# A change to a kernel

A Trainium2 kernel in raw Bass. Each change is traced through the code before it is run; then its result is given, and at the end why.

## The inputs

From the reference program:

~~~python
kernel_name = 'mk_conv_seq_d2_conv_nhwc128_r2_6e53fd'
~~~

The reference program's inputs, by name, type and shape:

~~~text
x: float32 [1, 256, 256, 64]
L0_conv_mask: float32 [1, 256, 256]
L0_conv_ln_w: float32 [64]
L0_conv_ln_b: float32 [64]
L0_conv_W_ap: float32 [64, 64]
L0_conv_b_ap: float32 [64]
L0_conv_W_ag: float32 [64, 64]
L0_conv_b_ag: float32 [64]
L0_conv_W_bp: float32 [64, 64]
L0_conv_b_bp: float32 [64]
L0_conv_W_bg: float32 [64, 64]
L0_conv_b_bg: float32 [64]
L0_conv_W_z: float32 [64, 64]
L0_conv_b_z: float32 [64]
L1_conv_ln1_w: float32 [64]
L1_conv_ln1_b: float32 [64]
L1_conv_left1: float32 [64, 64]
L1_conv_left2: float32 [64, 64]
L1_conv_right1: float32 [64, 64]
L1_conv_right2: float32 [64, 64]
L1_conv_ln2_w: float32 [64]
L1_conv_ln2_b: float32 [64]
L1_conv_out_w: float32 [64, 64]
L1_conv_gate: float32 [64, 64]
~~~

## The kernel

This version passes the check below. Parts that the changes do not touch are left out, as marked.

~~~python
from contextlib import ExitStack
import concourse.bass as bass
from concourse import mybir
F32 = mybir.dt.float32
BF16 = mybir.dt.bfloat16
ALU = mybir.AluOpType
ACT = mybir.ActivationFunctionType
P = 128
C = 64
N = 256
HALVES = N // P
EPS = 1e-5
ROOT_C = C ** 0.5
# ... lines 14 to 16 left out
COLS = 8
STEPS = P // COLS
GRP = 16
GROUPS = P // GRP
CHUNKS = HALVES * GROUPS
CG = 8
GROUPS_C = C // CG
RING = 4
CHUNK_RING = 4
# ... lines 26 to 36 left out
def chunk_of(k):
# ... lines 38 to 41 left out
    elif k < 6 * CHUNKS:
# ... lines 43 to 51 left out
for _k in range(DIRECT, K_END):
    if _k < 4 * CHUNKS:
        LOAD_OF[_k] = _k
    elif _k < 6 * CHUNKS:
# ... lines 56 to 70 left out
P_LAGS = dict(stats=0, root=0, centre=0, norm=1, turn=1, turn_out=2, mix=2, spread=-1,
              gate=1, gate_out=3, scale=3, load=3, residual=4, store=5, gate_load=-3, project=0, gates=1, make=1)
LATE_Z_LAGS = dict(Z_LAGS, turn_x=4, xt=5, col=5, store=6)
LAGS = {
# ... lines 75 to 84 left out
    "p alone": dict(P_LAGS, centre=1, norm=2, turn=2, turn_out=3, mix=3, spread=0, gate=2, gate_out=3, scale=4,
                    load=3, residual=4, store=5),
}
def schedule():
# ... lines 89 to 113 left out
             [128 + 2 * n, 129 + 2 * n], spill=(1, 0, (n - 20) // 3) if n in (20, 23, 26, 29) else None)
    contraction(4, {}, {2 * n: (1, 1, n) for n in range(4)})
    for n in range(STEPS):
        tick("p with chunks", P_BASE + n, [192 + 2 * n, 193 + 2 * n])
    contraction(5)
    for n in range(STEPS):
        tick("p with chunks", P_BASE + STEPS + n, [224 + 2 * n, 225 + 2 * n])
    contraction(6)
    for n in range(STEPS):
        tick("p in contraction", P_BASE + 2 * STEPS + n, unit=(7, n))
    tick("end")
    for n in range(STEPS):
        tick("p alone", P_BASE + 3 * STEPS + n)
    for _ in range(9):
# ... lines 128 to 134 stand in the diff
    steps, halves, of_half = {}, {}, {}
    for t, (phase, m, hs, _, _) in enumerate(TICKS):
        for stage, lag in LAGS.get(phase, {}).items():
            if stage in ("project", "gates", "make"):
                for h in hs:
                    halves.setdefault((stage, t + lag), []).append(h)
                    of_half[(stage, h)] = t + lag
            elif m is not None:
                steps.setdefault((stage, t + lag), []).append(m)
                of_half[(stage, "step", m)] = t + lag
    return steps, halves, of_half
DUE_STEPS, DUE_HALVES, TICK_OF = due_stages()
for _q in range(3):
    _ahead = next(t for t, tick in enumerate(TICKS) if tick[3] == (_q, UNITS - 4))
# ... lines 149 to 186 left out
    groups, before = 0, {}
# ... lines 188 to 211 left out
def triangle_layers(nc, x, mask, ln_w, ln_b, W_ap, b_ap, W_ag, b_ag, W_bp, b_bp, W_bg, b_bg,
# ... lines 213 to 217 left out
    x1_dram = nc.dram_tensor("x1", [N, N, C], F32).ap()
    spill_dram = [nc.dram_tensor(f"spill{n}", [P, HALVES, C, P], F32).ap() for n in range(2)]
    with ExitStack() as ctx:
        def sb(name, shape, dt=F32):
            return ctx.enter_context(nc.sbuf_tensor(name, shape, dt))
        def sem(name):
            return ctx.enter_context(nc.semaphore(name))
# ... lines 225 to 240 left out
        sig = sb("sig", [P, 2, C, COLS])
# ... lines 242 to 256 left out
        ident = sb("ident", [P, P])
# ... lines 258 to 265 left out
        bz_rows = sb("bz_rows", [P, C], BF16)
        ln2 = sb("ln2", [P, 2])
        c_eps = sb("c_eps", [P, COLS])
        minus_half = sb("minus_half", [P, COLS])
        banks = [ctx.enter_context(nc.psum_tensor(f"bank{n}", [P, 2, 512], F32)) for n in range(2)]
        ps_t = ctx.enter_context(nc.psum_tensor("ps_t", [P, COLS // 2, P], F32))
        ps_w = ctx.enter_context(nc.psum_tensor("ps_w", [P, COLS, C], F32))
        newton_p = ps_w[:, 0:2, :].rearrange("p a c -> p (a c)")[:, 0:8 * COLS].rearrange(
            "p (n s t) -> p n s t", n=4, s=2)
        newton_b = banks[0][:, 0, 0:8 * COLS].rearrange("p (n s t) -> p n s t", n=4, s=2)
        ps_x = ctx.enter_context(nc.psum_tensor("ps_x", [P, 2, COLS, P], BF16))
        ps_g = [ps_x[:, n].bitcast(F32).rearrange("p t c -> p (t c)").rearrange(
            "p (t c) -> p t c", c=C) for n in range(2)]
        first_loaded, loaded = sem("first_loaded"), sem("loaded")
# ... lines 280 to 285 stand in the diff
        chunk_landed = [sem(f"chunk_landed{n}") for n in range(CHUNK_RING)]
        gchunk_landed = [sem(f"gchunk_landed{n}") for n in range(2)]
        gate_spread = sem("gate_spread")
        xt_stored = [sem(f"xt_stored{n}") for n in range(2)]
        col_done = sem("col_done")
        col_stored = [sem(f"col_stored{n}") for n in range(4)]
        spilled = [[sem(f"spilled{n}{kh}") for kh in range(HALVES)] for n in range(2)]
        restored = [sem(f"restored{n}") for n in range(GROUPS_C)]
        stats_done, var_done, rooted = sem("stats_done"), sem("var_done"), sem("rooted")
        newton, rooted_z = sem("newton"), sem("rooted_z")
        centred_v, centred_p = sem("centred_v"), sem("centred_p")
        normed, high_done = sem("normed"), sem("high_done")
        low_v, low_p = sem("low_v"), sem("low_p")
        x_turned, xt_done = sem("x_turned"), sem("xt_done")
        projected, gated, made = sem("projected"), sem("gated"), sem("made")
        masked_p, masked_v = sem("masked_p"), sem("masked_v")
        contracted, quad_done = sem("contracted"), sem("quad_done")
        turned, turned_out = sem("turned"), sem("turned_out")
        mixed, added = sem("mixed"), sem("added")
        gate_mm, gate_sig, scaled, summed = (sem("gate_mm"), sem("gate_sig"), sem("scaled"),
                                             sem("summed"))
        def low_by(m):
            if m < 0:
                return low_v, START
            return low_p if low_on_pool(m) else low_v, START + LOWERED[m]
        def centred_by(m):
            if m < 0:
                return centred_v, START
            return centred_p if centre_on_pool(m) else centred_v, START + CENTRED[m]
# ... lines 315 to 321 stand in the diff
            return xc[:, m % 2]
        def root_of(m):
            if by_newton(m):
                return newton_of(newton_pair(m))[:, 2 + m // 2 % 2, m % 2]
            return rstd[:, m % 2]
        scratch = quad[:, :, :].rearrange("p j c -> p (j c)")
        at = [0]
        def temp(rows, width):
            at[0] += width
            assert at[0] <= P * C
            return scratch[0:rows, at[0] - width:at[0]]
        resident = {q: memory.bitcast(BF16).rearrange("p (g j r) -> p g j r", g=GROUPS, j=P)
                    for q, memory in ((0, operand["lhs"][:, 1].rearrange("p c j -> p (c j)")), (2, scratch))}
        cols_staged = [opair[:, :, :].rearrange("p n k -> p (n k)").bitcast(BF16)]
        cols_staged += [staged[:, n] for n in range(STAGED - 1)]
        OWN_STAGED = Z_LATE
        def sig_both(s):
            return sig[:, s].rearrange("p c t -> p (c t)").rearrange("p (o c t) -> p o c t", o=2, c=C)
# ... lines 340 to 343 left out
        sets = [
# ... lines 345 to 348 left out
        raw = [temp(C, C if s[2] is None else 2 * C) for s in sets]
        scaled_w = [temp(C, C if s[2] is None else 2 * C) for s in sets]
        bias_row = [temp(1, 2 * C) if s[3] is not None else None for s in sets]
        norm_w = [temp(C, 1) for _ in range(2)]
        norm_b = [temp(C, 1) for _ in range(2)]
        fold = temp(C, P)
        put_bias = [temp(C, P) for _ in range(2)]
        bz = temp(P, C)
        bz_rest = [temp(P, C) for _ in range(2)]
        bz_part = [temp(P, C // 2).bitcast(BF16) for _ in range(3)]
        prep_ps = [ps_t[:, 0], banks[0][:, 1, 0:2 * C], ps_t[:, 1], ps_t[:, 2], ps_t[:, 3]]
# ... lines 360 to 371 left out
        def set_loads(n):
            dst, wg, wv, bg, bv, layer = sets[n]
            todo = [(raw[n][:, 0:C], wg)]
            if wv is not None:
                todo.append((raw[n][:, C:2 * C], wv))
            if bg is not None:
                todo += [(bias_row[n][:, 0:C], row(bg)), (bias_row[n][:, C:2 * C], row(bv))]
            return todo
        def norm_loads(n):
            w, b = ((ln_w, ln_b), (ln1_w, ln1_b))[n]
            return [(norm_w[n], column(w)), (norm_b[n], column(b))]
        FIRST_SET, OTHER_SETS = 1, (0, 2, 3, 4)
        first_loads = set_loads(FIRST_SET) + norm_loads(0)
        loads = [(mask_kj[:, :, :], mask[0].rearrange("(h p) j -> p h j", p=P))]
        loads += set_loads(0) + norm_loads(1)
        act_loads = set_loads(2) + set_loads(3) + set_loads(4)
        for n, v in enumerate((ln2_w, ln2_b)):
            act_loads += [(ln2[h * C:(h + 1) * C, n:n + 1], column(v)) for h in range(2)]
        act_loads.append((bz, row(b_z).broadcast_to([P, C])))
# ... lines 391 to 398 stand in the diff
            return columns.rearrange("p (j g r) -> p j g r", g=GROUPS, r=GRP)
        block = ctx.enter_context(nc.Block())
        @block.sync
        def _(sp):
            for s in x_stored:
                sp.sem_inc(s, 16)
            def load_x(m):
                kind, rh, ch, c0 = step(m)
                sp.wait_ge(*centred_by(m - RING))
                if m - RING >= X_BASE:
                    sp.wait_ge(x_stored[m % RING], 16 * ((m - RING - X_BASE) // RING + 2))
                if m == P_BASE:
                    for n in range(RING):
                        sp.wait_ge(x_stored[n], 16 * (4 * STEPS // RING + 1))
                src = x1_dram if kind == "p" else x3
                sp.dma_start(xin[:, m % RING], src[rh * P:(rh + 1) * P, ch * P + c0:ch * P + c0 + COLS, :]
                             ).then_inc(x_landed[m % RING], 16)
            def load_chunk(n):
                layer, _, kind, half, group, other = chunk_of(FIRST_OF[n])
                dst, landed = chunk[:, n % CHUNK_RING], chunk_landed[n % CHUNK_RING]
                if n < DIRECT + 2:
                    sp.wait_ge(projected, after(2 * CHUNKS - 1))
                    for b in range(4):
                        sp.wait_ge(col_stored[b], 16 * (Z_LATE - 2 * STEPS) // 4)
                elif n >= DIRECT + CHUNK_RING:
                    sp.wait_ge(projected, after(2 * LAST_OF[ring_before(n)] + 1))
                q = source_of(n)
                if kind == "row":
                    for b in range(2):
                        sp.wait_ge(xt_stored[b], 16 * (rows_through(STEPS * (q + 1) - 1) // 4))
                    sp.dma_start(dst.rearrange("p (g j r) -> p g j r", g=1, r=GRP),
                                 xt_dram[layer][half, :, group:group + 1, other * P:(other + 1) * P, :]
                                 ).then_inc(landed, 16)
                else:
                    for b in range(4):
                        sp.wait_ge(col_stored[b], 16 * STEPS // 4 * (q - 1))
                    sp.dma_start(dst.rearrange("p (j r) -> p j r", r=P),
                                 xcol_dram[other, :, GRP * group:GRP * (group + 1), :]
                                 ).then_inc(landed, 16)
            def load_gate(m):
                _, rh, ch, c0 = step(m)
                w = (m - P_BASE) // 2
                if w == 0:
                    for b in range(2):
                        sp.wait_ge(xt_stored[b], 16 * (rows_through(P_BASE - 1) // 4))
                if w == CHUNKS:
                    sp.wait_ge(projected, after(2 * K_END - 1))
                sp.wait_ge(gate_spread, after(w - 1 if w < CHUNKS else w - 2))
                sp.dma_start(gchunk_of(w).rearrange("p (g j r) -> p g j r", g=GROUPS, r=GRP),
                             xt_dram[1][rh, :, :, ch * P + c0:ch * P + c0 + GRP, :]
                             ).then_inc(gchunk_landed[w % 2], 16)
            def store_x(m):
                _, rh, ch, c0 = step(m)
                sp.wait_ge(added, after(m - X_BASE))
                sp.dma_start(x1_dram[rh * P:(rh + 1) * P, ch * P + c0:ch * P + c0 + COLS, :],
                             xin[:, m % RING]).then_inc(x_stored[m % RING], 16)
            def store_xt(m):
                kind, rh, ch, c0 = step(m)
                pair = m // 2
                sp.wait_ge(xt_done, after(m))
                sp.dma_start(xt_dram[kind == "x"][rh, :, :, ch * P + c0 - COLS:ch * P + c0 + COLS, :],
                             xt[:, pair % 2]).then_inc(xt_stored[pair % 2], 16)
            def store_cols(m):
                _, rh, _, c0 = step(m)
                sp.wait_ge(col_done, after(m))
                sp.dma_start(xcol_dram[rh, :, c0:c0 + COLS, :],
                             col_buffer(m).rearrange("p (j r) -> p j r", r=P)
                             ).then_inc(col_stored[m % 4], 16)
            def store_out(m):
                _, rh, ch, c0 = step(m)
                sp.wait_ge(summed, after(m - P_BASE))
                sp.dma_start(out3[rh * P:(rh + 1) * P, ch * P + c0:ch * P + c0 + COLS, :],
                             xin[:, m % RING]).then_inc(x_stored[m % RING], 16)
            def spill(layer, kh, part):
                if layer == 0:
                    if kh == 0:
                        sp.wait_ge(masked_p, 2 * C // 4 + C // 16 * (part + 1))
                    else:
                        sp.wait_ge(masked_v, UNITS // 4 * (part + 1))
                else:
                    sp.wait_ge(made, after(2 * (NEEDS[4] - (0 if kh else CHUNKS)) - 1))
                cs = slice(C // 4 * part, C // 4 * (part + 1))
                sp.dma_start(spill_dram[layer][:, kh, cs, :],
                             operand["lhs" if layer == 0 else "rhs"][:, kh, cs, :]
                             ).then_inc(spilled[layer][kh], 16)
            def restore(layer, group):
                q = 2 if layer == 0 else 6
                if group == 0:
                    for kh in range(HALVES):
                        sp.wait_ge(spilled[layer][kh], 16 * 4)
                sp.wait_ge(contracted, after(GROUPS_C * q + group))
                cs = slice(CG * group, CG * (group + 1))
                sp.dma_start(operand["lhs" if layer == 0 else "rhs"][:, :, cs, :],
# ... lines 492 to 505 stand in the diff
                    for dst, src in loads_diag:
                        sp.dma_start(dst, src).then_inc(loaded, 16)
                for m in due("keep", t):
                    store_x(m)
                for m in due("store", t, "zx"):
                    if m % 2 and by_rows(m):
                        store_xt(m)
                    if 2 * STEPS <= m < X_BASE:
                        store_cols(m)
                for m in due("store", t, "p"):
                    store_out(m)
                for n in LOADS_AT.get(t, []):
                    load_chunk(n)
# ... lines 519 to 526 left out
            for n in range(RING):
                sp.wait_ge(x_stored[n], 16 * (1 + 8 * STEPS // RING))
        @block.gpsimd
        def _(pool):
# ... lines 531 to 533 left out
            g.memset(ident[:, :], 0.0).then_inc(idents, 1)
# ... lines 535 to 538 left out
            g.memset(c_eps[:, :], C * EPS).then_inc(idents, 1)
            g.memset(ones_b[:, :], 1.0)
            pool.wait_ge(idents, 2)
            g.affine_select(out=ident[:, :], in_=ident[:, :], compare_op=ALU.not_equal, fill=1.0,
                            base=0, pattern=[[-1, P]], channel_multiplier=1).then_inc(idents, 1)
            chain = [0]
            def link(ins):
                chain[0] += 1
                ins.then_inc(prep_p, 1)
                pool.wait_ge(prep_p, chain[0])
            g.memset(fold, 0.0)
            for put in put_bias:
                g.memset(put, 0.0)
            link(g.memset(bz_rows[:, :], 0.0))
            pool.wait_ge(idents, 3)
            for h in range(2):
                last = g.tensor_scalar(fold[:, h * C + 1:(h + 1) * C], ident[0:C, 1:C], ROOT_C, None, ALU.mult)
            link(last)
# ... lines 557 to 577 stand in the diff
                g.tensor_tensor(part, part, table[:, kh, 0:P].unsqueeze(1).broadcast_to([P, 4, P]),
                                ALU.mult).then_inc(masked_p, 1)
            def root(m):
                if m - 2 >= X_BASE:
                    pool.wait_ge(normed, after(m - 2))
                pool.wait_ge(stats_done, after(m))
                g.tensor_tensor(var[:, m % 2], stats[:, m % 4, :, 2], c_eps[:, :], ALU.add).then_inc(var_done, 1)
                pool.wait_ge(var_done, after(m - X_BASE))
                g.tensor_tensor(rstd[:, m % 2], var[:, m % 2], minus_half[:, :], ALU.pow
                                ).then_inc(rooted, 1)
            def centre(m):
                kind, _, _, c0 = step(m)
                h = m % 2
                pool.wait_ge(stats_done, after(m))
# ... lines 592 to 595 left out
                if m >= LAST_BASE:
                    g.tensor_tensor(xc[:, h].rearrange("p t (g c) -> p t g c", c=CG), quadrant(7)[:, c0:c0 + COLS],
                                    stats[:, m % 4, :, 1:2].unsqueeze(3).broadcast_to([P, COLS, GROUPS_C, CG]),
                                    ALU.subtract).then_inc(centred_p, 1)
                    return
                src, lo = (quadrant(4)[:, c0:c0 + COLS], 0) if kind == "p" else (xin[:, m % RING], 1)
                g.tensor_tensor(xc[:, h, :, lo:], src[:, :, lo:],
                                stats[:, m % 4, :, 1:2].broadcast_to([P, COLS, C - lo]),
                                ALU.subtract).then_inc(centred_p, 1)
            def low(m):
                h = m % 2
                pool.wait_ge(high_done, after(m))
                g.tensor_tensor(split[:, h, :, 1, 1:], xc[:, h, :, 1:], split[:, h, :, 0, 1:],
                                ALU.subtract).then_inc(low_p, 1)
            def add_residual(m):
                pool.wait_ge(scaled, after(m - P_BASE))
                pool.wait_ge(x_landed[m % RING], 16 * (m // RING + 1))
                g.tensor_tensor(xin[:, m % RING], xin[:, m % RING], gt[:, m % 2], ALU.add
                                ).then_inc(summed, 1)
            for t in range(T_END):
                for m in due("low", t):
                    if low_on_pool(m):
                        low(m)
                for n in pool_masks_at(t):
                    mask_operand(n)
                for m in due("centre", t):
                    if centre_on_pool(m):
# ... lines 623 to 630 stand in the diff
        @block.scalar
        def _(act):
            a = nc.scalar
# ... lines 634 to 642 stand in the diff
                a.activation(put_bias[0][:, 0:1], norm_b[0], ACT.Copy)
                a.activation(scaled_w[FIRST_SET], raw[FIRST_SET], ACT.Copy, scale=norm_w[0]).then_inc(prep_a, 1)
# ... lines 645 to 668 stand in the diff
                act.wait_ge(made, after(h - 2))
                if together(h):
                    v = banks[s][:, :, :].rearrange("p b (t o c) -> p o c (b t)", o=2, c=2 * C)
                    a.activation(sig_both(s), v[:, :, 0:C, :], ACT.Sigmoid).then_inc(gated, 1)
                    return
                v = banks[s][:, :, :].rearrange("p b (t c) -> p c (b t)", c=2 * C)
                a.activation(sig[:, s], v[:, 0:C, :], ACT.Sigmoid).then_inc(gated, 1)
            def high(m):
                h = m % 2
                act.wait_ge(normed, after(m))
                act.wait_ge(x_turned, after(m - 2))
                a.activation(split[:, h, :, 0, 1:], normed_of(m)[:, :, 1:], ACT.Copy
                             ).then_inc(high_done, 1)
            def turn_out(m):
                o = m - X_BASE
                act.wait_ge(turned, after(o))
                act.wait_ge(mixed, after(o - pairs_of_buffers(m)))
                if o == 0:
                    act.wait_ge(col_stored[OWN_STAGED % 4], 16 * STEPS // 2)
                if m == PAIRED:
                    act.wait_ge(masked_v, 3 * UNITS)
                if m < P_BASE:
                    a.activation(opair_of(m), ps_t[:, :, :], ACT.Copy).then_inc(turned_out, 1)
                else:
                    a.activation(opair_of(m), ps_t[:, :, :], ACT.Identity, scale=ln2[:, 0:1],
                                 bias=ln2[:, 1:2]).then_inc(turned_out, 1)
            def xt_out(m):
                h, pair, q, c0 = m % 2, m // 2, m // STEPS, step(m)[3]
# ... lines 697 to 703 stand in the diff
                    dst = xt[:, pair % 2, :, COLS * h:COLS * (h + 1), :]
                    if n >= 2:
                        act.wait_ge(xt_stored[pair % 2], 16 * (n // 2))
                a.activation(dst.rearrange("p g j r -> p j g r"),
                             ps_x[:, h].rearrange("p j (g r) -> p j g r", r=GRP), ACT.Copy
                             ).then_inc(xt_done, 1)
            def col_out(m):
                act.wait_ge(x_turned, after(m))
                if m >= OWN_STAGED:
                    if m - STAGED >= OWN_STAGED:
                        act.wait_ge(col_stored[m % 4], 16 * ((m - STAGED - 2 * STEPS) // 4 + 1))
                elif m - 4 >= 2 * STEPS:
                    act.wait_ge(col_stored[m % 4], 16 * ((m - 4 - 2 * STEPS) // 4 + 1))
                else:
                    act.wait_ge(projected, after(m - 4))
                a.activation(col_buffer(m).rearrange("p (j r) -> p j r", r=P), ps_x[:, m % 2], ACT.Copy
                             ).then_inc(col_done, 1)
            def gate_out(m):
# ... lines 722 to 726 left out
                a.activation(gt[:, h], ps_g[h], ACT.Sigmoid).then_inc(gate_sig, 1)
            def spread_gate(m):
# ... lines 729 to 733 left out
                a.activation(by_vector(gspread[w % 2]), by_group(gchunk_of(w)), ACT.Copy).then_inc(gate_spread, 1)
            def fill_quadrant(e):
# ... lines 736 to 742 left out
                src = banks[n % 2][:, :, :].rearrange("p b (c j) -> p (b c) j", j=P)
                if q == 3:
                    dst = quadrant(3)[:, n * CG:(n + 1) * CG]
                    src = src.rearrange("p c (n b) -> p c b n", b=2)
                else:
                    dst = quadrant(7)[:, :, n] if q == 7 else quadrant(q)[:, :, n * CG:(n + 1) * CG]
                    src = src.rearrange("p c j -> p j c")
                a.activation(dst, src, ACT.Copy).then_inc(quad_done, 1)
            for t in range(T_END):
# ... lines 752 to 756 left out
                for m in due("turn_out", t):
                    if m >= LAST_BASE:
                        turn_out(m)
                for m in due("gate_out", t):
                    gate_out(m)
                if unit and unit[1] % 2 and unit[0] not in VECTOR_MASKS:
                    fill_quadrant(GROUPS_C * unit[0] + unit[1] // 2)
                for m in due("col", t):
                    col_out(m)
                for h in due_halves("gates", t):
                    gates(h)
                for m in due("high", t):
                    high(m)
                if t == 0:
# ... lines 771 to 781 stand in the diff
                        turn_out(m)
                for m in due("spread", t):
                    if m % 2 == 0:
                        spread_gate(m)
        @block.vector
        def _(dve):
            v = nc.vector
            for s in (stats_done, rooted_z, centred_v, normed, low_v, made, added, scaled):
                dve.sem_inc(s, START)
            for h in range(2):
                v.memset(split[:, h, :, 0, 0:1], 1.0)
                v.memset(split[:, h, :, 1, 0:1], 0.0)
            dve.wait_ge(idents, 3)
            v.tensor_copy(ident_b[:, :], ident[:, :]).then_inc(basics, 1)
            def keep_first():
# ... lines 797 to 811 stand in the diff
                if first_after_contraction(h):
                    dve.wait_ge(contracted, after(GROUPS_BEFORE[h] - 1))
                if h // 2 == 2 * CHUNKS:
                    dve.wait_ge(spilled[0][0], 16 * 4)
                if h // 2 == 2 * CHUNKS + GROUPS:
                    dve.wait_ge(spilled[0][1], 16 * 4)
                if h // 2 == 6 * CHUNKS:
                    dve.wait_ge(spilled[1][0], 16 * 4)
                if h // 2 == 6 * CHUNKS + GROUPS:
                    dve.wait_ge(spilled[1][1], 16 * 4)
                dve.wait_ge(gated, after(h))
                if h // 2 == 4 * CHUNKS:
                    dve.wait_ge(turned, after(3 * STEPS - 1))
                if together(h):
                    v0 = GRP * group + h % 4 * (COLS // 2)
                    for o, name in enumerate(("lhs", "rhs")):
                        ps = banks[s][:, :, :].rearrange("p b (t o c) -> p o c (b t)", o=2, c=2 * C)
                        last = v.tensor_tensor(operand_of(1, name, other)[:, :, v0:v0 + COLS // 2],
                                               ps[:, o, C:2 * C, :], sig_both(s)[:, o], ALU.mult)
                    last.then_inc(made, 1)
                    return
                dst = operand_of(layer, op, other)[:, :, GRP * group + COLS * s:GRP * group + COLS * (s + 1)]
                ps = banks[s][:, :, :].rearrange("p b (t c) -> p c (b t)", c=2 * C)
                v.tensor_tensor(dst, ps[:, C:2 * C, :], sig[:, s], ALU.mult).then_inc(made, 1)
            def mask_unit(q, u):
# ... lines 837 to 843 stand in the diff
            def statistics(m):
                kind, _, _, c0 = step(m)
                h = m % 2
                dve.wait_ge(*centred_by(m - 4))
                if m - 4 < X_BASE or m - 4 >= LAST_BASE:
                    dve.wait_ge(rooted_z, after(newton_pair(m - 4)))
                elif m - 4 < LAST_BASE:
                    dve.wait_ge(var_done, after(m - 4 - X_BASE))
                if kind == "z":
                    dve.wait_ge(x_landed[m % RING], 16 * (m // RING + 1))
                if kind == "x":
                    dve.wait_ge(added, after(m - X_BASE))
                if kind == "p":
                    dve.wait_ge(quad_done, after(GROUPS_C * (5 + (m - P_BASE) // STEPS) - 1))
                for c in range(0, COLS, 2):
                    if c:
                        root_in_gap()
                    if m >= LAST_BASE:
                        src = quadrant(7)[:, c0 + c:c0 + c + 2].rearrange("p a g c -> p g c a")
                    elif kind == "p":
                        src = quadrant(4)[:, c0 + c:c0 + c + 2].rearrange("p a c -> p c a")
                    else:
                        src = xin[:, m % RING, c:c + 2, :].rearrange("p a c -> p c a")
                    last = v.bn_stats(stats[:, m % 4, c:c + 2, :].rearrange("p a s -> p (a s)"), src)
# ... lines 868 to 920 left out
                                ).then_inc(added, 1)
            def centre(m):
                kind, _, _, c0 = step(m)
                h = m % 2
                if m - 2 >= P_BASE:
                    dve.wait_ge(turned, after(m - X_BASE - 2))
                else:
                    dve.wait_ge(*low_by(m - 2))
                dve.wait_ge(stats_done, after(m))
                src, lo = (quadrant(4)[:, c0:c0 + COLS], 0) if kind == "p" else (xin[:, m % RING], 1)
                v.tensor_tensor(xc[:, h, :, lo:], src[:, :, lo:],
                                stats[:, m % 4, :, 1:2].broadcast_to([P, COLS, C - lo]),
                                ALU.subtract).then_inc(centred_v, 1)
# ... lines 934 to 940 stand in the diff
                                root_of(m).unsqueeze(2).broadcast_to([P, COLS, C - lo]),
                                ALU.mult).then_inc(normed, 1)
            def low(m):
                h = m % 2
                dve.wait_ge(high_done, after(m))
                v.tensor_tensor(split[:, h, :, 1, 1:], normed_of(m)[:, :, 1:], split[:, h, :, 0, 1:],
                                ALU.subtract).then_inc(low_v, 1)
            def scale(m):
                n, h = m - P_BASE, m % 2
                dve.wait_ge(gate_sig, after(n))
                dve.wait_ge(mixed, after(m - X_BASE))
                v.tensor_tensor(gt[:, h], ps_w[:, :, :], gt[:, h], ALU.mult).then_inc(scaled, 1)
            for t in range(T_END):
# ... lines 954 to 978 left out
                for m in due("scale", t):
                    scale(m)
# ... lines 981 to 991 left out
                    while unfinished and unfinished[0][0] == m // 2:
                        root_in_gap()
                    normalise(m)
                    root_in_gap()
                for m in due("centre", t):
                    if not centre_on_pool(m):
                        centre(m)
                for m in due("add", t):
                    add(m)
                for m in due("norm", t, "x"):
                    normalise(m)
                while unfinished and unfinished[0][0] in begun_earlier:
                    root_in_gap()
# ... lines 1005 to 1014 stand in the diff
            for s in (x_turned, projected, contracted, turned, mixed, gate_mm):
                pe.sem_inc(s, START)
            pe.wait_ge(basics, 1)
            def prepare(n):
                w = C if sets[n][2] is None else 2 * C
                dst = prep_ps[n][:, 0:w]
                mm(dst, fold, scaled_w[n], start=True, stop=False)
                last = mm(dst, put_bias[sets[n][5]], raw[n], start=False, stop=sets[n][3] is None)
                if sets[n][3] is not None:
                    last = mm(dst, ident[0:1, :], bias_row[n], start=False, stop=True)
                return last
            def prepare_first():
                pe.wait_ge(prep_p, 3)
# ... lines 1028 to 1041 stand in the diff
                                                   mask_kj[:, ih, kh * P:(kh + 1) * P], ident[:, :])
                last.then_inc(prep_pe, 1)
            def project(h):
                k, s = h // 2, h % 2
                layer, op, kind, half, group, other = chunk_of(k)
# ... lines 1047 to 1053 stand in the diff
                elif k < DIRECT:
                    pe.wait_ge(xt_done, after(STEPS * (2 * other + 1) - 1))
                    buf = resident[2 * other]
                else:
                    n = LOAD_OF[k]
                    pe.wait_ge(chunk_landed[n % CHUNK_RING], 16 * ring_uses(n))
                    buf = chunk[:, n % CHUNK_RING]
                pe.wait_ge(made, after(h - 2))
                if first_after_contraction(h):
                    pe.wait_ge(quad_done, after(GROUPS_BEFORE[h] - 2 + s))
                if together(h):
                    ps = banks[s][:, :, :].rearrange("p b (t c) -> p (b t) c", c=4 * C)
                    for n in range(COLS // 2):
                        vec = h % 4 * (COLS // 2) + n
# ... lines 1068 to 1075 left out
                for n in range(COLS):
# ... lines 1077 to 1079 left out
                    elif kind == "row":
# ... lines 1081 to 1106 left out
            def turn(m):
# ... lines 1108 to 1111 left out
                if m < P_BASE:
                    pe.wait_ge(quad_done, after(GROUPS_C * (o // STEPS + 1) - 1))
                    if o < 3 * STEPS:
                        src = quadrant(0)[:, c0:c0 + COLS].rearrange("p (a b) c -> p a (b c)", b=2)
                    else:
                        src = quadrant(3)[:, :, :, c0 // 2:c0 // 2 + COLS // 2].rearrange("p c b n -> p n (c b)")
                else:
                    pe.wait_ge(normed, after(m))
                    src = xc[:, m % 2].rearrange("p (a b) c -> p a (b c)", b=2)
                for n in range(COLS // 2):
                    last = nc.tensor.transpose(ps_t[:, n, :], src[:, n], ident[:, :])
                last.then_inc(turned, 1)
            def mix(m):
# ... lines 1125 to 1127 left out
                if m < P_BASE:
# ... lines 1129 to 1131 left out
                    mm(ps_w[:, :, :], ones_b[:, :],
                       bz_rows[:, :].unsqueeze(1).broadcast_to([P, COLS, C]), start=True, stop=True)
# ... lines 1134 to 1162 left out
            for t in range(T_END):
                unit = unit_at(t)
                if unit and unit[0] in VECTOR_MASKS:
                    contract(*unit)
                for m in due("turn_x", t):
                    turn_x(m)
                for m in due("gate", t):
                    gate_product(m)
                if unit and unit[0] not in VECTOR_MASKS:
                    contract(*unit)
                for h in due_halves("project", t):
                    project(h)
                for m in due("turn", t, "x"):
                    turn(m)
                for m in due("mix", t):
                    mix(m)
                for m in due("turn", t, "p"):
# ... lines 1180 to 1188 stand in the diff
        'L0_conv_b_bg', 'L0_conv_W_z', 'L0_conv_b_z', 'L1_conv_ln1_w', 'L1_conv_ln1_b',
        'L1_conv_left1', 'L1_conv_left2', 'L1_conv_right1', 'L1_conv_right2', 'L1_conv_ln2_w',
        'L1_conv_ln2_b', 'L1_conv_out_w', 'L1_conv_gate']
_OUTS = [((1, 256, 256, 64), 'float32')]
def kernel(**inputs):
    import numpy as _np
    import concourse.bacc as _bacc
    from concourse import mybir as _mybir
    from concourse.bass_utils import run_bass_kernel_spmd as _run
    nc = _bacc.Bacc("TRN2", target_bir_lowering=False, num_devices=1, dynamic_dma_scratch_size=2048)
    arrays, args = {}, []
    for name in _INS:
        a = _np.ascontiguousarray(inputs[name])
        arrays[f"in_{name}_dram"] = a
# ... lines 1203 to 1210 left out
~~~

## The check

Each version is built for the chip and then run in the instruction-level simulator with its race detector on. The run must end, and the outputs must be finite and agree with the reference within bounds. A version can fail by a data race, a semaphore race, a deadlock, NaN or inf, wrong values, a read of memory that it has not written, or a refusal by the build. The simulator fills memory that was never written with NaN and refuses most reads of bytes that still belong to an earlier tile.

## Change 1, to the kernel above

~~~diff
--- before.py
+++ after.py
@@ -128,7 +128,10 @@
         tick("end")
     return ticks
 Z_HALF, Z_LATE = 52, 56
-OTHERS_AT = 7
+OTHERS_AT = 5
+ACT_LOADS = 3
+OTHERS_GAP = 3
+OTHERS_DONE = OTHERS_AT + 4 * OTHERS_GAP
 TICKS = schedule()
 T_END = len(TICKS)
 def due_stages():
@@ -280,6 +283,7 @@
         zeroed = sem("zeroed")
         idents, basics = sem("idents"), sem("basics")
         prep_p, prep_a, prep_pe = sem("prep_p"), sem("prep_a"), sem("prep_pe")
+        scaled_a, kept_a, masks_turned = sem("scaled_a"), sem("kept_a"), sem("masks_turned")
         ready = sem("ready")
         x_landed = [sem(f"x_landed{n}") for n in range(RING)]
         x_stored = [sem(f"x_stored{n}") for n in range(RING)]
@@ -315,7 +319,7 @@
         def newton_of(pair):
             return newton_p if 2 * pair < X_BASE else newton_b
         normed_p = ps_t[:, :, :].rearrange("p n (a c) -> p (n a) c", c=C)
-        NORMED_P = OTHERS_AT + 7
+        NORMED_P = OTHERS_DONE + 2
         def normed_of(m):
             if NORMED_P <= m < X_BASE and not low_on_pool(m):
                 return normed_p
@@ -391,8 +395,9 @@
         loads_diag = [(w_out[n][h * C:(h + 1) * C, h * C:(h + 1) * C], w)
                       for n, w in enumerate((W_z, out_w)) for h in range(2)]
         loads_diag += [(w_pairs[h:P:2, h * C:(h + 1) * C], W_z) for h in range(2)]
+        sp_loads, act_loads = act_loads[ACT_LOADS:], act_loads[:ACT_LOADS]
         FIRST_LOADED = 16 * len(first_loads)
-        LOADED = 16 * (len(loads) + len(act_loads) + len(loads_diag))
+        LOADED = 16 * (len(loads) + len(act_loads) + len(sp_loads) + len(loads_diag))
         def by_group(columns):
             return columns.rearrange("p (g j r) -> p j g r", g=GROUPS, r=GRP)
         def by_vector(columns):
@@ -492,14 +497,12 @@
                              spill_dram[layer][:, :, cs, :]).then_inc(restored[group], 16)
             for m in range(RING):
                 load_x(m)
-            for dst, src in first_loads:
-                sp.dma_start(dst, src).then_inc(first_loaded, 16)
             for t in range(T_END):
                 for m in due("load", t):
                     if m >= RING:
                         load_x(m)
                 if t == 1:
-                    for dst, src in loads:
+                    for dst, src in loads + sp_loads:
                         sp.dma_start(dst, src).then_inc(loaded, 16)
                 if t == 3:
                     sp.wait_ge(zeroed, 1)
@@ -557,21 +560,23 @@
             for h in range(2):
                 last = g.memset(fold[0:1, h * C + 1:(h + 1) * C], -ROOT_C)
             link(last)
-            def prepare_bias():
-                pool.wait_ge(loaded, LOADED)
-                link(g.tensor_copy(bz_part[0], bz))
-                link(g.tensor_tensor(bz_rest[0], bz, bz_part[0], ALU.subtract))
-                link(g.tensor_copy(bz_part[1], bz_rest[0]))
-                link(g.tensor_tensor(bz_rest[1], bz_rest[0], bz_part[1], ALU.subtract))
-                link(g.tensor_copy(bz_part[2], bz_rest[1]))
-                for n in range(3):
-                    last = g.tensor_copy(bz_rows[32 * n:32 * n + 1, :], bz_part[n][32 * n:32 * n + 1, :])
-                link(last)
+            def prepare_bias(n):
+                if n == 0:
+                    pool.wait_ge(loaded, LOADED)
+                if n % 2 == 0:
+                    link(g.tensor_copy(bz_part[n // 2], bz if n == 0 else bz_rest[n // 2 - 1]))
+                else:
+                    link(g.tensor_tensor(bz_rest[n // 2], bz if n == 1 else bz_rest[0], bz_part[n // 2],
+                                         ALU.subtract))
+                if n == 4:
+                    for i in range(3):
+                        last = g.tensor_copy(bz_rows[32 * i:32 * i + 1, :], bz_part[i][32 * i:32 * i + 1, :])
+                    link(last)
             def mask_operand(n):
                 kh, c = n // (C // 4) % 2, 4 * (n % (C // 4))
                 op, table = ("rhs", mask_kj) if n < 2 * C // 4 else ("lhs", mask_ki)
                 if n == 0:
-                    pool.wait_ge(prep_a, 5)
+                    pool.wait_ge(masks_turned, 1)
                 if c == 0:
                     pool.wait_ge(made, after(CHUNKS * (n // (C // 4) + 1) - 1))
                 part = operand[op][:, kh, c:c + 4, :]
@@ -623,8 +628,8 @@
                         centre(m)
                 for m in due("residual", t):
                     add_residual(m)
-                if t == OTHERS_AT + 1:
-                    prepare_bias()
+                if OTHERS_AT <= t < OTHERS_AT + 5:
+                    prepare_bias(t - OTHERS_AT)
                 for m in due("root", t):
                     if not by_newton(m):
                         root(m)
@@ -634,9 +639,12 @@
             for s in (high_done, xt_done, col_done, gated, quad_done, turned_out, gate_sig,
                       gate_spread):
                 act.sem_inc(s, START)
+            for dst, src in first_loads:
+                act.dma_start(dst, src).then_inc(first_loaded, 16)
+            act.wait_ge(idents, 3)
+            a.activation(sig[0:1, 0, 0, 0:1], ident[0:1, 0:1], ACT.Sigmoid)
             for dst, src in act_loads:
                 act.dma_start(dst, src).then_inc(loaded, 16)
-            act.wait_ge(idents, 3)
             def prepare_first():
                 act.wait_ge(prep_p, 1)
                 act.wait_ge(first_loaded, FIRST_LOADED)
@@ -645,24 +653,23 @@
             def keep_first():
                 act.wait_ge(prep_pe, 1)
                 a.activation(sets[FIRST_SET][0][:, 0, :], prep_ps[FIRST_SET], ACT.Copy).then_inc(prep_a, 1)
-            def prepare_others():
-                act.wait_ge(loaded, LOADED)
-                a.activation(put_bias[1][:, 0:1], norm_b[1], ACT.Copy)
-                a.activation(ln2[:, 0:1], ln2[:, 0:1], ACT.Copy, scale=ROOT_C)
-                for n in OTHER_SETS:
-                    last = a.activation(scaled_w[n], raw[n], ACT.Copy, scale=norm_w[sets[n][5]])
-                last.then_inc(prep_a, 1)
-            def keep_others():
-                act.wait_ge(prep_pe, 2)
-                for n in OTHER_SETS:
-                    w = C if sets[n][2] is None else 2 * C
-                    last = a.activation(sets[n][0][:, 0, :], prep_ps[n][:, 0:w], ACT.Copy)
-                last.then_inc(prep_a, 1)
+            def prepare_other(i):
+                n = OTHER_SETS[i]
+                if i == 0:
+                    act.wait_ge(loaded, LOADED)
+                    a.activation(put_bias[1][:, 0:1], norm_b[1], ACT.Copy)
+                    a.activation(ln2[:, 0:1], ln2[:, 0:1], ACT.Copy, scale=ROOT_C)
+                a.activation(scaled_w[n], raw[n], ACT.Copy, scale=norm_w[sets[n][5]]).then_inc(scaled_a, 1)
+            def keep_other(i):
+                n = OTHER_SETS[i]
+                act.wait_ge(prep_pe, 2 + i)
+                w = C if sets[n][2] is None else 2 * C
+                a.activation(sets[n][0][:, 0, :], prep_ps[n][:, 0:w], ACT.Copy).then_inc(kept_a, 1)
             def keep_masks():
-                act.wait_ge(prep_pe, 3)
+                act.wait_ge(prep_pe, 2 + len(OTHER_SETS))
                 a.activation(mask_ki[:, 0, :], ps_t[:, 0:2, :].rearrange("p a b -> p (a b)"), ACT.Copy)
                 a.activation(mask_ki[:, 1, :], ps_t[:, 2:4, :].rearrange("p a b -> p (a b)"), ACT.Copy
-                             ).then_inc(prep_a, 1)
+                             ).then_inc(masks_turned, 1)
             def gates(h):
                 s = h % 2
                 act.wait_ge(projected, after(h))
@@ -697,7 +704,7 @@
                 n = (rows_through(m) - 1) // 2
                 act.wait_ge(x_turned, after(m))
                 if m == 2 * STEPS:
-                    act.wait_ge(ready, 2)
+                    act.wait_ge(ready, 1 + len(OTHER_SETS))
                 if q in resident:
                     dst = resident[q][:, :, c0:c0 + COLS, :]
                 else:
@@ -771,11 +778,12 @@
                     prepare_first()
                 if t == 2:
                     keep_first()
-                if t == OTHERS_AT:
-                    prepare_others()
-                if t == OTHERS_AT + 2:
-                    keep_others()
-                if t == OTHERS_AT + 4:
+                for i in range(len(OTHER_SETS)):
+                    if t == OTHERS_AT + OTHERS_GAP * i:
+                        prepare_other(i)
+                    if t == OTHERS_AT + OTHERS_GAP * i + 2:
+                        keep_other(i)
+                if t == OTHERS_DONE + 2:
                     keep_masks()
                 for m in due("turn_out", t):
                     if m < LAST_BASE:
@@ -797,15 +805,14 @@
                 w = sets[FIRST_SET][0]
                 dve.wait_ge(prep_a, 2)
                 v.tensor_tensor(w[:, 1, :], prep_ps[FIRST_SET], w[:, 0, :], ALU.subtract).then_inc(ready, 1)
-            def keep_others():
-                dve.wait_ge(prep_a, 4)
-                for n in OTHER_SETS:
-                    w = C if sets[n][2] is None else 2 * C
-                    if n == OTHER_SETS[-1]:
-                        dve.wait_ge(prep_p, 9)
-                    last = v.tensor_tensor(sets[n][0][:, 1, :], prep_ps[n][:, 0:w], sets[n][0][:, 0, :],
-                                           ALU.subtract)
-                last.then_inc(ready, 1)
+            def keep_other(i):
+                n = OTHER_SETS[i]
+                w = C if sets[n][2] is None else 2 * C
+                dve.wait_ge(kept_a, i + 1)
+                if i == len(OTHER_SETS) - 1:
+                    dve.wait_ge(prep_p, 9)
+                v.tensor_tensor(sets[n][0][:, 1, :], prep_ps[n][:, 0:w], sets[n][0][:, 0, :],
+                                ALU.subtract).then_inc(ready, 1)
             def make(h):
                 layer, op, kind, half, group, other = chunk_of(h // 2)
                 s = h % 2
@@ -837,7 +844,7 @@
                 op, low_kh, high_kh = VECTOR_MASKS[q]
                 table, half = (mask_ki, P * (q == 1)) if op == "lhs" else (mask_kj, P)
                 dve.wait_ge(made, after(2 * NEEDS[q] - 1))
-                dve.wait_ge(prep_a, 5)
+                dve.wait_ge(masks_turned, 1)
                 part = operand[op][:, low_kh:high_kh, CG // 2 * u:CG // 2 * (u + 1), :]
                 v.tensor_tensor(part, part, table[:, low_kh:high_kh, half:half + P].unsqueeze(2).broadcast_to(
                     [P, high_kh - low_kh, CG // 2, P]), ALU.mult).then_inc(masked_v, 1)
@@ -934,7 +941,7 @@
             def normalise(m):
                 h, lo = m % 2, 0 if m >= P_BASE else 1
                 if NORMED_P <= m < NORMED_P + 2:
-                    dve.wait_ge(prep_a, 5)
+                    dve.wait_ge(masks_turned, 1)
                 dve.wait_ge(*centred_by(m))
                 dve.wait_ge(*((rooted_z, after(newton_pair(m))) if by_newton(m) else (rooted, after(m - X_BASE))))
                 v.tensor_tensor(normed_of(m)[:, :, lo:], xc[:, h, :, lo:],
@@ -1005,10 +1012,11 @@
                 for m in due("low", t, "x"):
                     if not low_on_pool(m):
                         low(m)
-                if t == 2:
+                if t == 3:
                     keep_first()
-                if t == OTHERS_AT + 2:
-                    keep_others()
+                for i in range(len(OTHER_SETS)):
+                    if t == OTHERS_AT + OTHERS_GAP * i + 3:
+                        keep_other(i)
         @block.tensor
         def _(pe):
             mm = nc.tensor.matmul
@@ -1028,14 +1036,15 @@
                 pe.wait_ge(prep_a, 1)
                 pe.wait_ge(first_loaded, FIRST_LOADED)
                 prepare(FIRST_SET).then_inc(prep_pe, 1)
-            def prepare_others():
-                pe.wait_ge(prep_a, 3)
-                pe.wait_ge(loaded, LOADED)
-                for n in OTHER_SETS:
-                    last = prepare(n)
-                last.then_inc(prep_pe, 1)
+            def prepare_other(i):
+                pe.wait_ge(scaled_a, i + 1)
+                if i == 0:
+                    pe.wait_ge(loaded, LOADED)
+                else:
+                    pe.wait_ge(ready, 1 + i)
+                prepare(OTHER_SETS[i]).then_inc(prep_pe, 1)
             def turn_masks():
-                pe.wait_ge(ready, 2)
+                pe.wait_ge(ready, 1 + len(OTHER_SETS))
                 for kh in range(HALVES):
                     for ih in range(HALVES):
                         last = nc.tensor.transpose(ps_t[:, 2 * kh + ih, :],
@@ -1047,7 +1056,7 @@
                 if h == 0:
                     pe.wait_ge(ready, 1)
                 if h == 2 * CHUNKS:
-                    pe.wait_ge(ready, 2)
+                    pe.wait_ge(ready, 1 + len(OTHER_SETS))
                 if k < CHUNKS:
                     pe.wait_ge(col_done, after(h))
                     buf = chunk[:, k % 2]
@@ -1180,9 +1189,10 @@
                     turn(m)
                 if t == 1:
                     prepare_first()
-                if t == OTHERS_AT + 1:
-                    prepare_others()
-                if t == OTHERS_AT + 4:
+                for i in range(len(OTHER_SETS)):
+                    if t == OTHERS_AT + OTHERS_GAP * i + 1:
+                        prepare_other(i)
+                if t == OTHERS_DONE + 1:
                     turn_masks()
 _INS = ['x', 'L0_conv_mask', 'L0_conv_ln_w', 'L0_conv_ln_b', 'L0_conv_W_ap', 'L0_conv_b_ap',
         'L0_conv_W_ag', 'L0_conv_b_ag', 'L0_conv_W_bp', 'L0_conv_b_bp', 'L0_conv_W_bg',
~~~

### Trace

1. Hunks in order.
- Constants: `OTHERS_AT` 7→5, `ACT_LOADS = 3`, `OTHERS_GAP = 3`, `OTHERS_DONE = 17`.
- New semaphores `scaled_a`, `kept_a`, `masks_turned`.
- `NORMED_P` 14→19; `normed_p` is a view of `ps_t`.
- `act_loads` split, tail to `sp_loads`; `LOADED` adds it.
- SP: `first_loads` removed; `sp_loads` issued at t == 1.
- Pool: `prepare_bias(n)` over ticks 5..9; mask wait on `masks_turned`.
- ACT: issues `first_loads`; dummy Sigmoid into `sig[0:1, 0, 0, 0:1]` from `ident`; `prepare_other(i)`, `keep_other(i)`; `keep_masks` waits `prep_pe` 6; `ready` wait 2→5.
- DVE: `keep_other(i)`; three waits renamed or kept; `keep_first` at t == 3.
- PE: `prepare_other(i)`; `ready` waits 2→5; `turn_masks` at t == 18.

2. Load counts. Set 1 uses the full `prep_ps[FIRST_SET]` of width 2·C. `act_loads` keeps 3 entries, the rest go to `sp_loads`; `LOADED` sums `loads`, `act_loads`, `sp_loads`, `loads_diag`, the same total as before. Every waiter uses the full `LOADED` or `FIRST_LOADED`, never a partial count, so no wait on these can be met by different increments. The moved DMAs are plain fp32 copies, and both SP and ACT are HWDGE issuers.

3. New timeline. ACT `prepare_other` at 5, 8, 11, 14; PE at 6, 9, 12, 15; ACT `keep_other` at 7, 10, 13, 16; DVE `keep_other` at 8, 11, 14, 17; PE `turn_masks` at 18; ACT `keep_masks` at 19.

4. Semaphore values by hand.
- `prep_pe`: 1 after `prepare_first`, 2..5 after i = 0..3, 6 after `turn_masks`. Waits: `2 + i` gives 2, 3, 4, 5; `keep_masks` 6. These match.
- `ready`: 1 from `keep_first`, 2..5 from `keep_other`. PE i = 1 waits 2, i = 3 waits 4; `turn_masks`, `project(2*CHUNKS)` and `xt_out` wait 5.
- `scaled_a`, `kept_a`: one producer (ACT), counts 1..4, waits `i + 1`.
- `prep_a`: now reaches 2 only; the remaining waits are 1 (PE) and 2 (DVE). The waits on 3, 4, 5 are all removed or renamed in the diff.
- `prep_p`: three links in set-up, then n = 0..4 give 4..8, and the last link gives 9. DVE waits 9 at i = 3; the count agrees.
Each counter has a single producing engine.

5. PSUM banks of the staggered sets. `ps_t` is 4 × 128 × 4 B = 2 KiB, one bank. `OTHER_SETS` 0, 2, 3, 4 map to `ps_t[:, 0..3]`. Can PE write set i+1 while ACT or DVE reads set i of that bank? PE i ≥ 1 waits `ready >= 1 + i`, given by DVE `keep_other(i-1)` on completion, which itself waited `kept_a >= i`. ACT's read of set i waits `prep_pe >= 2 + i`, DVE's read waits `kept_a >= i + 1`. The chain PE → ACT → DVE → PE is closed on every link. `start=True` of set i+1 clears the bank's bits, but set i's group is finished and read by then. `turn_masks` waits `ready` 5, after the last DVE read.

6. `prepare_other(0)` operands. The removed `prep_a >= 3` is replaced by `scaled_a >= 1`. That increment sits on the `scaled_w[0]` activation, issued after the `put_bias[1]` and `ln2` activations on ACT's strict FIFO queue; the first-set path covers `put_bias[0]` by the same pattern, and here sets using `put_bias[1]` also wait on later increments. `fold` is covered by `prep_p >= 3` in `prepare_first`.

7. `normed_p` on `ps_t`. For m from 19 up to `X_BASE`, DVE writes it where `low_on_pool(m)` is false; m = 19 and 20 wait `masks_turned >= 1`, attached to the last read of `ps_t` in `keep_masks`. Steps below 19 use `xc`. Is there a cycle? ACT `keep_masks` (tick 19) needs PE `turn_masks` (tick 18), which needs DVE `keep_other(3)` (tick 17), placed in DVE's order before `normalise(19)` provided its tick exceeds 17. The norm lag is left out; with any lag ≥ 0 the order holds. ACT's `high(19)` comes before `keep_masks` only if due at tick ≤ 19, and `high` follows `normalise` by the later stage. The slack NORMED_P − keep_masks tick falls from 3 to 0, which is tight but not shown to fail.

8. `keep_first` on DVE moved to the end of tick 3. It reads `banks[0][:, 1]` after `prep_a >= 2`. PE `project(0)` waits `ready >= 1` before writing `banks[0]`. A cycle needs DVE to wait, at tick ≤ 3, on `project(0)` through `make(0)`. The tick of `make(0)` is left out. `project(0)` needs `col_done` of step 0, after stats, centre, norm, high, low, `turn_x` and `col`, so it lies several ticks in.

9. Late set availability. `project(32)` and `xt_out(32)` wait `ready` 5, given at DVE tick 17; both belong to step 32 or later. `scratch` (in `quad`) is overwritten by `resident[2]` only after that wait, and `prep_p >= 9` ahead of `ready` 5 covers Pool's use of `bz`. Pool's `mask_operand(0)` waits `masks_turned` after `made` of 16 halves in practice; ACT's tick 19 needs nothing from Pool past tick 9 except lows of earlier steps.

10. Pool at tick 5 waits `LOADED`. `loads_diag` are issued at SP t == 3 after `zeroed`; SP's loads before that wait on centring of steps ≤ 3 or so, earlier than tick 5. No cycle appears in the printed lines.

11. The dummy activation. Read: `ident[0:1, 0:1]` after `act.wait_ge(idents, 3)`, written by memset and `affine_select`; legal for ScalarE, SBUF fp32. Write: `sig[0:1, 0, 0, 0:1]`, with no `then_inc`. The next writer of those bytes is `gates(0)`, `a.activation(sig[:, 0], ...)`, on the same engine. Is the write-after-write ordered? No semaphore names the dummy, but `prepare_first` follows it on ACT's strict FIFO queue and increments `prep_a`; PE waits `prep_a >= 1`, then `project(0)` increments `projected`, and `gates(0)` waits `act.wait_ge(projected, after(h))`. The chain passes through an increment issued after the dummy. DVE's read of `sig` follows `gated`. The value written is overwritten before any read.

12. Weighing. Counts agree, the `ps_t` bank is serialised link by link, and the values computed are unchanged. The riskiest new accesses are the dummy write to `sig`, closed through `prep_a` and `act.wait_ge(projected, after(h))`, and PE's staggered writes into `ps_t`, closed by `pe.wait_ge(ready, 1 + i)`. A deadlock from the reduced slack in step 7 is possible only through lags that are left out. The version is expected to pass.

Verdict before the run: it passes the check (chance of passing: 72 in 100).

### Result

The version passed the check. It also gave the right result on a Trainium2 chip.

## Why change 1 passed

A near version failed with a data race:

~~~text
RaceCondition: Serialization hazard (Pool instruction with Q7 core 2 reading SBUF partitions 32-47 then Pool instruction with Q7 core 0 reading SBUF partitions 32-47): the earlier instruction is Pool instruction #40 and engine Pool is only synchronized with Pool instructions through #39 when the current instruction issues; two Q7 cores both reading, or both writing, the same 16 SBUF partitions at the same time can corrupt data and hang the Pool engine (seen on trn2 hardware). Make the Pool engine wait for the earlier instruction's completion before it issues the current one.
Earlier instruction:
[cut]
~~~

From that version to this one:

~~~diff
--- before.py
+++ after.py
@@ -566,8 +566,8 @@
                 if n % 2 == 0:
                     link(g.tensor_copy(bz_part[n // 2], bz if n == 0 else bz_rest[n // 2 - 1]))
-                elif n < 5:
+                else:
                     link(g.tensor_tensor(bz_rest[n // 2], bz if n == 1 else bz_rest[0], bz_part[n // 2],
                                          ALU.subtract))
-                else:
+                if n == 4:
                     for i in range(3):
                         last = g.tensor_copy(bz_rows[32 * i:32 * i + 1, :], bz_part[i][32 * i:32 * i + 1, :])
@@ -629,5 +629,5 @@
                 for m in due("residual", t):
                     add_residual(m)
-                if OTHERS_AT <= t < OTHERS_AT + 6:
+                if OTHERS_AT <= t < OTHERS_AT + 5:
                     prepare_bias(t - OTHERS_AT)
                 for m in due("root", t):
~~~

The narrowest place is the tail of `prepare_bias` on Pool: three copies `g.tensor_copy(bz_rows[32 * i:32 * i + 1, :], bz_part[i][32 * i:32 * i + 1, :])`, of which only the last is linked. The i = 1 copy reads partition 32 and writes partition 32.

The deciding rule comes from the message: two Q7 cores may not both read, or both write, the same 16 partitions unless Pool waits for the earlier instruction. The Trainium skill, GPSIMD Engine Reference, says consecutive Pool instructions are no barrier between cores.

`if n == 4:` keeps the copies directly behind `link(g.tensor_copy(bz_part[2], ...))`, whose `pool.wait_ge(prep_p, chain[0])` waits for 8, so the instruction before them has completed. `link(last)`, count 9, closes the other side. The same link protected them in the original kernel.

The near version moved them to n = 5, tick 10, so any loop work on Pool between the end of tick 9's `prepare_bias` and that point of tick 10 was issued between link 8 and the copies, and link 8's wait does not cover its completion. The cut message names only Pool #40, core 2 then core 0, on partitions 32-47. The diff moves only these three copies, and of them only i = 1 touches partitions 32-47, so it is one of the pair; the other is likely a 128-partition loop instruction. The near version on a chip: not run.

The trace in hindsight. The outcome was reached without examining the real risk. Step 4 counted the `prep_p` links correctly (4..8, then 9), and step 10 checked Pool only for a cycle; no step looked at the Pool neighbours of the unlinked `bz_rows` copies. Step 12 named `sig` and `ps_t` as riskiest; step 5's chain does close `ps_t`.

One detail of step 9 is false as an order of waits: for n = 0 the printed `mask_operand` waits `masks_turned` first and `made` second. Its claim that ACT's tick 19 needs only lows from Pool past tick 9 is unproved, since Pool's `centre` also feeds `normalise` through `centred_by`.

Steps 7 and 8 rested on left-out lags; step 8's "several ticks in", step 9's "in practice" and step 10's "≤ 3 or so" were guesses. The run ended and the chip result was right, which settles the deadlock doubts of steps 7, 8 and 10.

To carry over. When a linked chain of Pool instructions is spread over loop ticks, check each instruction's new predecessor on Pool: a copy on a single partition needs a wait or an explicit drain ahead of it that covers all earlier Pool work in which another Q7 core reads the 16 partitions that the copy reads, or writes those that it writes, or that work can still be in flight.
